# A change to a kernel

A Trainium2 kernel in raw Bass. Each change is traced through the code before it is run; then its result is given, and at the end why.

## The inputs

From the reference program:

~~~python
kernel_name = 'mk_lm_tower_d1_tok_ids512_r4_b3e938'
~~~

The reference program's inputs, by name, type and shape:

~~~text
x: int32 [32, 96]
L0_tok_emb: float32 [8000, 128]
L0_tok_Wq: float32 [128, 128]
L0_tok_bq: float32 [128]
L0_tok_Wk: float32 [128, 128]
L0_tok_bk: float32 [128]
L0_tok_Wv: float32 [128, 128]
L0_tok_bv: float32 [128]
L0_tok_attn_scale: float32 [128]
L0_tok_Wo: float32 [128, 128]
L0_tok_bo: float32 [128]
L0_tok_g1: float32 [128]
L0_tok_beta1: float32 [128]
L0_tok_W1: float32 [128, 512]
L0_tok_bf1: float32 [512]
L0_tok_W2: float32 [512, 128]
L0_tok_bf2: float32 [128]
L0_tok_g2: float32 [128]
L0_tok_beta2: float32 [128]
L0_attn_Wq: float32 [1024, 128]
L0_attn_Wk: float32 [1024, 128]
L0_attn_Wv: float32 [1024, 128]
L0_attn_Wo: float32 [128, 1024]
L0_ffn_ln1_g: float32 [128]
L0_ffn_ln1_b: float32 [128]
L0_ffn_Wr: float32 [128, 64]
L0_ffn_codebook: float32 [64, 64]
L0_ffn_W1: float32 [64, 128, 512]
L0_ffn_b1: float32 [64, 512]
L0_ffn_W2: float32 [64, 512, 128]
L0_ffn_b2: float32 [64, 128]
L0_ffn_Ws1: float32 [128, 256]
L0_ffn_bs1: float32 [256]
L0_ffn_Ws2: float32 [256, 128]
L0_ffn_bs2: float32 [128]
L0_ffn_ffln_g: float32 [128]
L0_ffn_ffln_b: float32 [128]
L0_ffn_Wf1: float32 [128, 512]
L0_ffn_bf1: float32 [512]
L0_ffn_Wf2: float32 [512, 128]
L0_ffn_bf2: float32 [128]
~~~

## The kernel

This version passes the check below. Parts that the changes do not touch are left out, as marked.

~~~python
from contextlib import ExitStack
import concourse.bass as bass
import numpy as np
from concourse import mybir
F32 = mybir.dt.float32
I32 = mybir.dt.int32
U32 = mybir.dt.uint32
ACT = mybir.ActivationFunctionType
ALU = mybir.AluOpType
AX = mybir.AxisListType
B, N, D = 32, 96, 128
G = 2
PAIRS = B // G
TN = G * N
# ... lines 15 to 17 left out
E, DR, TOPK, DSH = 64, 64, 2, 256
# ... lines 19 to 21 left out
MAXT = -(-((T * TOPK - E) // TILE + E) // RING) * RING
RESULT_LOADS = ((0, 1), (1, 2), (2, PAIRS))
TABN = E * T
# ... lines 25 to 28 left out
CPB = QM // CQ
CH = G * CPB
# ... lines 31 to 44 left out
def wait(eng, sem, value, most=None):
    if known(value):
        if most is not None:
            value = min(value, most)
        if value <= 0:
            return
    eng.wait_ge(sem, value)
# ... lines 52 to 65 left out
def at(n, k, stage, *which):
    p = n - k
    if not known(p) or 0 <= p < PAIRS:
        stage(p, *which)
def program(nc, io, out):
    with ExitStack() as ctx:
        def sb(name, shape, dt=F32):
            return ctx.enter_context(nc.sbuf_tensor(name, shape, dt))
# ... lines 74 to 83 left out
        iota_e = sb("iota_e", [128, E])
# ... lines 85 to 87 left out
        x1bT = sb("x1bT", [D, TN])
# ... lines 89 to 95 left out
        w2 = sb("w2", [D, FC, D])
        spread = sb("spread", [128, PAIRS * G * TOPK * D])
        raw = spread[:, 0:4 * H * D].rearrange("p (a n) -> p a n", a=4)
        mh = sb("mh", [D, H * D])
        vo = sb("vo", [D, H * D])
        wr = sb("wr", [D, DR])
        cbT = sb("cbT", [DR, E])
        ws1 = sb("ws1", [D, DSH])
        ws2 = sb("ws2", [D, SC2, D])
        wf1 = sb("wf1", [D, DFF])
        wf2 = sb("wf2", [D, FC, D])
        cols = sb("cols", [D, 11 + FC + SC2 + FC])
        bq, bk, ascale = cols[:, 0:1], cols[:, 1:2], cols[:, 2:3]
        ln1_g, ln1_b, ffln_g, ffln_b = (cols[:, i:i + 1] for i in range(3, 7))
        bv, g1, beta1, bf2 = (cols[:, i:i + 1] for i in range(7, 11))
        bf1 = cols[:, 11:11 + FC]
        bs1 = cols[:, 11 + FC:11 + FC + SC2]
        fbf1 = cols[:, 11 + FC + SC2:]
        apad = sb("apad", [D, 64])
        neghalf = sb("neghalf", [N, 2 * G])
        bs2q = sb("bs2q", [N, D])
        tok_i = sb("tok_i", [N, B], I32)
        tok_f = sb("tok_f", [N, B])
        neg_f = sb("neg_f", [N, B])
        eidx = sb("eidx", [N, B], I32)
        choice = sb("choice", [N, B * TOPK], I32)
        res = sb("res", [N, PAIRS, G, D])
        hall = sb("hall", [D, PAIRS, TN])
        gaps = sb("gaps", [N, PAIRS * G])
        gap_e = sb("gap_e", [N, PAIRS * G])
        wts = sb("wts", [N, PAIRS, G * TOPK])
        tid_now = sb("tid_now", [N, G * TOPK], I32)
        slot_now = sb("slot_now", [N, G * TOPK], I32)
        hm = sb("hm", [N, G, D])
# ... lines 130 to 136 stand in the diff
        p1 = sb("p1", [128, SPLIT, N])
        p1T = sb("p1T", [N, G, N])
        x1 = sb("x1", [N, G, D])
        x1h = sb("x1h", [N, G, D])
        x1T = sb("x1T", [D, TN])
        hid = sb("hid", [D, FC, TN])
        xg = sb("xg", [N, G, D])
        h0 = sb("h0", [N, G, D])
        xa = sb("xa", [N, G, D])
        xaT = sb("xaT", [D, TN])
        gT = sb("gT", [D, H, TN])
        vv = sb("vv", [N, G, H * D])
        pr_all = sb("pr", [128, G * H, N])
        pr = pr_all[0:N, :, :]
        sentinel = pr_all[:, :, :].rearrange("p a n -> p (a n)").bitcast(I32)
        prT = sb("prT", [N, G * H, N])
        mx2 = sb("mx2", [N, G * H])
        es2 = sb("es2", [N, G * H])
        rs2 = sb("rs2", [N, G * H])
        h1n = sb("h1n", [N, G, D])
        tn = sb("tn", [N, G, D])
        rT = sb("rT", [DR, TN])
        top = sb("top", [N, G, 8])
        topi = sb("topi", [N, G, 8], U32)
        topf = sb("topf", [N, G * TOPK])
        oh = sb("oh", [N, G, TOPK, E])
        ohs = sb("ohs", [N, G, E])
        cums = sb("cums", [N, G, E])
        cum = cums[:, 0, :]
        rjunk = sb("rjunk", [N, G * TOPK, E])
        rank = sb("rank", [N, G * TOPK])
        slotf = sb("slotf", [N, G * TOPK])
        stat = {n: sb("stat_" + n, [N, G, 6]) for n in ("x1", "x2", "h0", "h1")}
        mv = {n: sb("mv_" + n, [N, G, 2]) for n in ("x1", "x2", "h0", "h1")}
        rstd = {n: sb("rstd_" + n, [N, G]) for n in ("x1", "x2", "h0")}
        ve = {n: sb("ve_" + n, [N, G]) for n in ("x1", "x2", "h0")}
        ve_h = sb("ve_h", [N, 2 * G])
        rstd_h = sb("rstd_h", [N, 2 * G])
        cntf = sb("cntf", [MAXT, E])
        cnti = sb("cnti", [MAXT, E], I32)
        ntf = sb("ntf", [MAXT, E])
        tend = sb("tend", [MAXT, E])
        le = sb("le", [MAXT, E])
        lejunk = sb("lejunk", [MAXT, E])
        tcol = sb("tcol", [MAXT, 8])
        ui = sb("ui", [MAXT, 1], I32)
        tinfo = sb("tinfo", [MAXT, 4])
        ttab = sb("ttab", [1, MAXT + 3], I32)
        trow = sb("trow", [MAXT, 1], I32)
        idrows = sb("idrows", [MAXT, TILE], I32)
        idf = sb("idf", [MAXT, TILE])
        wbuf = sb("wbuf", [D, RING, WCOLS])
        b2buf = sb("b2buf", [TILE, RING, D])
        iall = sb("iall", [TILE, MAXT], I32)
        igather = sb("igather", [TILE, RING], I32)
        iscatter = sb("iscatter", [TILE, RING], I32)
        hrow = [sb(f"hrow{r}", [TILE, D]) for r in range(RING)]
        hbT = sb("hbT", [D, 2, TILE])
        act_h = sb("act_h", [D, 2, DFF])
        eo = [sb(f"eo{r}", [TILE, D]) for r in range(RING)]
        tbuf = sb("tbuf", [D, 2, CW])
        ring = [tbuf[:, 0, :], tbuf[:, 1, :], spread[:, 4 * H * D:4 * H * D + CW],
                wbuf[:, :, :].rearrange("p a n -> p (a n)")[:, 0:CW]]
        er = spread[0:N, :].rearrange("p (a g k d) -> p a g k d", a=PAIRS, g=G, k=TOPK)
        wl = sb("wl", [N, G * TOPK])
        sh = sb("sh", [D, SC2, TN])
        of = sb("of", [N, G, D])
        hm1, hm2, rh, rh2, fn, fT, fh = x1, xs, x1h, xg, xa, xT, hid
        fstat, fmv, fve, frstd = stat["x1"], mv["x1"], ve["x1"], rstd["x1"]
# ... lines 206 to 214 stand in the diff
        p_rank = p_ranks.rearrange("p (g n) -> p g n", g=G)
        p_o = b_o[0:N, 0:G * D].rearrange("p (g n) -> p g n", g=G)
        s = {n: ctx.enter_context(nc.semaphore("s_" + n)) for n in [
            "ids", "ld_a", "ld_b", "late", "consts", "gate", "pool_c", "tab_init", "setup_mm", "setup",
            "raw_mm", "raw_ev", "emb0", "emb1", "emb2", "xs", "kept", "xs_t", "xT", "qk", "qk_ev", "add", "tanh", "score",
            "nmax", "exp1", "p1t", "p1T", "vp", "vp_ev", "att", "x1", "x1h", "x1_t", "x1T", "x1bT", "f", "f_ev", "y2",
            "x2", "h0_rows", "xa", "xa_t", "xaT", "hg", "hg_ev", "hv", "hv_ev", "s2", "s2_ev", "exp2", "rs2", "pn",
            "t2", "t2_ev", "o_init", "o", "h1n", "res", "tn", "tn_t", "hT", "r", "rT", "lg", "routed", "gap",
            "oh", "rank_ps", "rank", "slot", "tid", "scat", "tn_st", "gap_e", "wts", "chain",
            *[f"{m}_{n}" for m in ("var", "rstd") for n in ("x1", "x2", "h0", "h1")],
            "cnt", "tinfo", "trow", "ttab", "idrows", "idf", "ids_t", "iall", "cg", "cs",
            *[f"{n}{r}" for n in ("w", "h", "st") for r in range(RING)],
            "tr", "hbT", "g1", "silu", "g2", "eo",
            *[f"er{i}" for i in range(len(RESULT_LOADS))], "sh_ps", "sh", "ys", "fve", "frstd", "fn", "fT_ps",
            "fT", "f1", "fa", "f2", "of", "out"]}
        s_w, s_h, s_st = ([s[f"{n}{r}"] for r in range(RING)] for n in ("w", "h", "st"))
        BANK_S = [big[1], big[0], big[2], big[0]]
        BANK_T = [big[1], big[2], big[0], big[2]]
        BANK_G = [big[0], big[1], big[2], big[0]]
        BANK_V = [big[1], big[2], big[0], big[1]]
        block = ctx.enter_context(nc.Block())
        def gate(eng, sem, value):
            eng.wait_ge(sem, value)
            eng.sem_inc(s["gate"], 1)
        def turns_less(eng, n):
            at = MAXT + n
            return eng.value_load(ttab[0:1, at:at + 1], min_val=T * TOPK // TILE // RING - n,
                                  max_val=MAXT // RING - n)
        def pair_of(t, p):
            return t[:, bass.ds(p, 1), :, :].rearrange("p a g d -> p (a g) d")
        @block.sync
        def _(sp):
            def load(dst, src, sem):
                sp.dma_start(dst, src).then_inc(sem, 16)
# ... lines 249 to 273 left out
            def store_tokens(p):
                gate(sp, s["tn"], p + 1)
                rows = tok_dram[bass.ds(p * TN * TOPK, TN * TOPK), :]
# ... lines 277 to 284 left out
            def load_tile(u, r, again=True):
# ... lines 286 to 288 left out
                e = sp.value_load(ttab[0:1, bass.ds(t, 1)], min_val=0, max_val=E - 1)
# ... lines 290 to 299 left out
            for i, (first, past) in enumerate(RESULT_LOADS):
                sp.dma_start(er[:, first:past, :, :, :].rearrange("n a g k d -> n (a g) (k d)"),
                             eo_dram[first * TN * TOPK:past * TN * TOPK, :].rearrange(
# ... lines 303 to 313 left out
        def _(pool):
# ... lines 315 to 333 left out
            pool.iota(iota_e[:, :], [[1, E]], base=0, channel_multiplier=0,
# ... lines 335 to 342 left out
                pool.tensor_copy(pair_of(res, p), xs[:, :, :]).then_inc(s["kept"], 1)
            def root(p, n):
                pool.wait_ge(s["var_" + n], p + 1)
                pool.tensor_tensor(rstd[n][:, :], ve[n][:, :], neghalf[:, 0:G], ALU.pow)\
                    .then_inc(s["rstd_" + n], 1)
            def roots_h1(p):
                pool.wait_ge(s["var_h1"], p + 1)
                pool.tensor_tensor(rstd_h[:, :], ve_h[:, :], neghalf[:, :], ALU.pow).then_inc(s["rstd_h1"], 1)
            def normalise(p, k):
                pool.wait_ge(s["rs2"], 4 * p + k + 1)
                v = pr[:, 4 * k:4 * k + 4, :]
                pool.tensor_tensor(v, v, rs2[:, 4 * k:4 * k + 4].unsqueeze(2).to_broadcast([N, 4, N]),
                                   ALU.mult).then_inc(s["pn"], 1)
            def take_ids(p):
                if known(p) and p == 0:
                    pool.wait_ge(s["tab_init"], 16)
                if not (known(p) and p == 0):
                    gate(pool, s["scat"], p * 16 * G * TOPK)
                pool.tensor_copy(tid_now[:, :], choice[:, bass.ds(p * G * TOPK, G * TOPK)]).then_inc(s["tid"], 1)
                gate(pool, s["slot"], p + 1)
                gate(pool, s["tid"], p + 1)
            def scatter_ids(p, g):
                for k in range(TOPK):
                    j = g * TOPK + k
                    pool.indirect_dma_start(
                        tab_dram, bass.IndirectOffsetOnAxis(ap=slot_now[:, j:j + 1].bitcast(U32), axis=0),
                        tid_now[:, j:j + 1], None, bounds_check=TABN - 1,
                        oob_is_err=False).then_inc(s["scat"], 16)
            def body(n):
                at(n, 2, root, "x2")
                at(n, 3, normalise, 1)
                at(n, 2, root, "h0")
                at(n, 3, normalise, 2)
                at(n, 3, normalise, 3)
# ... lines 377 to 386 stand in the diff
            pool.indirect_dma_start(
                idrows[:, :], None, tab_dram.rearrange("(a b) n -> a (b n)", b=TILE),
                bass.IndirectOffsetOnAxis(ap=trow[:, :].bitcast(U32), axis=0),
                bounds_check=TABN // TILE - 1, oob_is_err=False).then_inc(s["idrows"], 16)
            pool.wait_ge(s["ttab"], 1)
            turns = turns_less(pool, 0)
            pool.wait_ge(s["tn_st"], 16 * TOPK * PAIRS)
            def gather_tile(u, r, again=True):
                t = u * RING + r
                gate(pool, s["cg"], t + 1)
                if again:
                    gate(pool, s["tr"], t - RING + 1)
                pool.indirect_dma_start(
                    hrow[r][:, :], None, tok_dram,
                    bass.IndirectOffsetOnAxis(ap=igather[:, r:r + 1].bitcast(U32), axis=0),
                    bounds_check=TOPK * T - 1, oob_is_err=False).then_inc(s_h[r], 16)
            def scatter_tile(u, r):
                t = u * RING + r
                gate(pool, s["cs"], t + 1)
                gate(pool, s["eo"], t + 1)
                pool.indirect_dma_start(
                    eo_dram, bass.IndirectOffsetOnAxis(ap=iscatter[:, r:r + 1].bitcast(U32), axis=0),
                    eo[r][:, :], None, bounds_check=TOPK * T - 1, oob_is_err=False).then_inc(s_st[r], 16)
            for r in range(RING):
                gather_tile(0, r, again=False)
            gather_tile(1, 0)
            gather_tile(1, 1)
            gather_tile(1, 2)
            scatter_tile(0, 0)
            gather_tile(1, 3)
            scatter_tile(0, 1)
            with pool.Fori(2, turns) as u:
                gather_tile(u, 0)
# ... lines 420 to 443 left out
        def _(act):
            act.preload_act_table(ACT.Exp)
            def tanh(p, c):
                act.wait_ge(s["add"], p * CH + c + 1)
                v = ring[c % TRING]
                act.activation(v, v, ACT.Tanh).then_inc(s["tanh"], 1)
            def xT_copy(p):
                act.wait_ge(s["xs_t"], p + 1)
                act.activation(xT[:, :], b_t[:, 0:TN], ACT.Identity).then_inc(s["xT"], 1)
# ... lines 453 to 457 left out
            def x1T_affine(p):
                act.wait_ge(s["x1_t"], p + 1)
                act.activation(x1T[:, :], b_t[:, 0:TN], ACT.Identity, bias=beta1, scale=g1).then_inc(s["x1T"], 1)
                act.activation(x1bT[:, :], b_t[:, 0:TN], ACT.Identity, bias=b1f2[:, :], scale=g1)\
                    .then_inc(s["x1bT"], 1)
            def relu(p, k):
                act.wait_ge(s["f"], 2 * p + k + 1)
                for j in range(2):
                    c = 2 * k + j
                    last = act.activation(hid[:, c, :], [big[2], big[1]][k][:, j * TN:(j + 1) * TN], ACT.Relu,
                                          bias=bf1[:, c:c + 1])
                last.then_inc(s["f_ev"], 1)
            def xaT_copy(p):
                act.wait_ge(s["xa_t"], p + 1)
                act.activation(xaT[:, :], b_t[:, 0:TN], ACT.Identity).then_inc(s["xaT"], 1)
            def g_copy(p, k):
                act.wait_ge(s["hg"], 4 * p + k + 1)
                act.activation(gT[:, 2 * k:2 * k + 2, :].rearrange("p a n -> p (a n)"),
                               BANK_G[k][:, 0:2 * TN], ACT.Identity).then_inc(s["hg_ev"], 1)
# ... lines 477 to 490 left out
            def hT_affine(p):
                act.wait_ge(s["tn_t"], p + 1)
                act.activation(hall[:, bass.ds(p, 1), :].rearrange("p a n -> p (a n)"), b_t[:, 0:TN],
                               ACT.Identity, bias=ln1_b, scale=ln1_g).then_inc(s["hT"], 1)
            def rT_copy(p):
                act.wait_ge(s["r"], p + 1)
                act.activation(rT[:, :], p_rT, ACT.Identity).then_inc(s["rT"], 1)
# ... lines 498 to 575 left out
            def silu_shared(p):
                act.wait_ge(s["sh_ps"], p + 1)
                for c in range(SC2):
                    last = act.activation(sh[:, c, :], b_t[:, c * TN:(c + 1) * TN], ACT.Silu,
                                          bias=bs1[:, c:c + 1])
                last.then_inc(s["sh"], 1)
            def silu_last(p):
                for c in range(FC):
                    if c % 2 == 0:
                        act.wait_ge(s["f1"], 2 * p + c // 2 + 1)
                    act.activation(fh[:, c, :], big[c // 2][:, (c % 2) * TN:(c % 2 + 1) * TN],
                                   ACT.Silu, bias=fbf1[:, c:c + 1]).then_inc(s["fa"], 1)
            def f_affine(p):
                act.wait_ge(s["fT_ps"], p + 1)
                act.activation(fT[:, :], b_o[:, 0:TN], ACT.Identity, bias=ffln_b, scale=ffln_g)\
# ... lines 591 to 601 left out
            silu_last(PAIRS - 2)
            f_affine(PAIRS - 1)
            silu_last(PAIRS - 1)
        @block.vector
        def _(dve):
            class Chain:
                count, base, first = 0, None, 0
                def __init__(self, links):
                    self.links = links
                def link(self, ins):
                    self.count += 1
                    ins.then_inc(s["chain"], 1)
                def now(self):
                    return self.count if self.base is None else self.base + self.count
                def wait(self):
                    dve.wait_ge(s["chain"], self.now())
                def gate(self):
                    gate(dve, s["chain"], self.now())
                def enter(self, n):
                    self.start, self.first = self.count, n
                def at(self, n):
                    self.base = n * self.links + (self.start - self.first * self.links)
                    self.count = 0
                def leave(self, n):
                    assert self.count == self.links, self.count
                    self.base, self.count = None, self.start + (n - self.first) * self.links
            ch = Chain(DVE_LINKS)
            dve.wait_ge(s["ids"], 16)
            ch.link(dve.tensor_copy(tok_f[:, :], tok_i[:, :]))
            ch.wait()
            ch.link(dve.tensor_scalar(neg_f[:, :], tok_f[:, :], 0.0, float(VOCAB), ALU.is_lt, ALU.mult))
            ch.wait()
            ch.link(dve.tensor_tensor(tok_f[:, :], tok_f[:, :], neg_f[:, :], ALU.add))
            ch.wait()
# ... lines 636 to 655 stand in the diff
                    kv.unsqueeze(1).unsqueeze(1).to_broadcast([D, SPLIT * QG, CQ, N]), ALU.add)\
                    .then_inc(s["add"], 1)
            def x_rows(p):
                if known(p) and p == 0:
                    dve.wait_ge(s["emb0"], 16 * G)
                elif known(p) and p <= 2:
                    dve.wait_ge(s["emb1"], 16 * G * 2)
                else:
                    dve.wait_ge(s["emb2"], 16 * G * (PAIRS - 3))
                wait(dve, s["xs_t"], p)
                wait(dve, s["kept"], p)
                dve.scalar_tensor_tensor(xs[:, :, :], pair_of(res, p), float(np.float32(D) ** np.float32(0.5)),
                                         pe_rows[:, :].unsqueeze(1).to_broadcast([N, G, D]),
                                         ALU.mult, ALU.add).then_inc(s["xs"], 1)
            def setup(p):
                if not (known(p) and p == 0):
                    return
                dve.wait_ge(s["setup_mm"], 1)
                dve.wait_ge(s["ld_b"], 16 * (2 + len(ROWS)))
                dve.tensor_scalar(bs2q[:, :], row["bs2"][:, :], SHARED, None, ALU.mult)
                dve.tensor_copy(wvo[:, :], big[0][:, 0:D])
                ch.link(dve.tensor_tensor(v_bias[:, :], big[0][0:N, D:2 * D], row["bo"][:, :], ALU.add))
                gate(dve, s["chain"], ch.now())
                dve.sem_inc(s["setup"], 1)
            def products(p):
                if not (known(p) and p == 0):
                    return
                for i in range(4):
                    dve.wait_ge(s["raw_mm"], i + 1)
                    bank = [big[0], big[1], big[2], b_o][i]
                    dst = (mh if i < 2 else vo)[:, (i % 2) * 512:(i % 2 + 1) * 512]
                    if i < 2:
                        dve.tensor_scalar(dst, bank[:, :], -SCALE, None, ALU.mult).then_inc(s["raw_ev"], 1)
                    else:
                        dve.tensor_copy(dst, bank[:, :]).then_inc(s["raw_ev"], 1)
            def v_rows(p):
                dve.wait_ge(s["vp"], p + 1)
                wait(dve, s["att"], p)
                dve.tensor_tensor(vrow[:, :, 0:D], p_vp, v_bias[:, :].unsqueeze(1).to_broadcast([N, G, D]),
                                  ALU.add).then_inc(s["vp_ev"], 1)
            def softmax1_max(p):
                dve.wait_ge(s["score"], CH * (p + 1))
# ... lines 698 to 719 left out
            def x1_rows(p):
# ... lines 721 to 724 left out
                for g in range(G):
                    last = dve.scalar_tensor_tensor(x1[:, g, :], p_att[:, g, 0:D], rsum[:, g:g + 1],
                                                    pair_of(res, p)[:, g, :], ALU.mult, ALU.add)
                last.then_inc(s["x1"], 1)
                dve.wait_ge(s["x1"], p + 1)
                variance(p, "x1", x1)
            def x1_norm(p):
                dve.wait_ge(s["rstd_x1"], p + 1)
                for g in range(G):
                    last = dve.tensor_scalar(x1h[:, g, :], x1[:, g, :], mv["x1"][:, g, 0:1], rstd["x1"][:, g:g + 1],
                                             ALU.subtract, ALU.mult)
                last.then_inc(s["x1h"], 1)
            def x2_rows(p):
                dve.wait_ge(s["y2"], p + 1)
                variance(p, "x2", p_y)
                for g in range(G):
                    last = dve.scalar_tensor_tensor(xg[:, g, :], p_y[:, g, :], mv["x2"][:, g, 0:1],
                                                    row["g2"][:, :], ALU.subtract, ALU.mult)
                last.then_inc(s["x2"], 1)
            def x2_norm(p):
                dve.wait_ge(s["rstd_x2"], p + 1)
                dve.wait_ge(s["x2"], p + 1)
                wait(dve, s["o_init"], p)
                for g in range(G):
                    last = dve.scalar_tensor_tensor(h0[:, g, :], xg[:, g, :], rstd["x2"][:, g:g + 1],
# ... lines 750 to 772 left out
            def h1_stats(p):
# ... lines 774 to 788 left out
            def route(p):
                gate(dve, s["lg"], p + 1)
                for g in range(G):
                    last = dve.max(top[:, g, :], p_lg[:, g, :])
                ch.link(last)
                ch.gate()
                for g in range(G):
                    last = dve.max_index(topi[:, g, :], top[:, g, :], p_lg[:, g, :])
# ... lines 797 to 799 left out
            def one_hot(p):
# ... lines 801 to 803 left out
                ch.link(dve.tensor_tensor(
                    oh[:, :, :, :].rearrange("p g k e -> p (g k) e"),
                    iota_e[0:N, :].unsqueeze(1).to_broadcast([N, G * TOPK, E]),
                    topf[:, :].unsqueeze(2).to_broadcast([N, G * TOPK, E]), ALU.is_equal))
# ... lines 808 to 811 left out
            def ranks(p):
                gate(dve, s["rank_ps"], p + 1)
                for g in range(G):
                    for k in range(TOPK):
                        j = g * TOPK + k
                        last = dve.tensor_tensor_reduce(rjunk[:, j, :], p_rank[:, g, :], oh[:, g, k, :], 1.0, 0.0,
                                                        ALU.mult, ALU.add, rank[:, j:j + 1])
                last.then_inc(s["rank"], 1)
                dve.tensor_tensor(cums[:, 0, :], cums[:, 1, :], ohs[:, 1, :], ALU.add)
                dve.wait_ge(s["rank"], p + 1)
                ch.link(dve.scalar_tensor_tensor(slotf[:, :], topf[:, :], float(T), rank[:, :], ALU.mult, ALU.add))
                wait(dve, s["scat"], p * 16 * G * TOPK)
                ch.wait()
                dve.tensor_scalar(slot_now[:, :], slotf[:, :], 1.0, None, ALU.mult).then_inc(s["slot"], 1)
            def body(n):
                at(n, 0, add, 2)
                at(n, 1, softmax1_max)
                at(n, 2, x2_rows)
                at(n, 3, mask_max, 3)
                at(n, 3, inv_sums, 1)
                at(n, 0, add, 3)
                at(n, 1, p1T_copy)
                at(n, 2, x2_norm)
                at(n, 3, inv_sums, 2)
                at(n, 0, add, 4)
                at(n, 0, setup)
                at(n, 2, xa_norm)
                at(n, 3, inv_sums, 3)
                at(n, 4, route)
                at(n, 0, add, 5)
                at(n, -1, x_rows)
                at(n, 1, x1_rows)
                at(n, 4, one_hot)
                at(n, 0, add, 6)
                at(n, 1, x1_norm)
# ... lines 847 to 857 stand in the diff
                at(n, 3, h1_norm)
                at(n, 2, mask_max, 2)
            in_turns(dve, body, ch)
            dve.wait_ge(s["cnt"], 1)
            ch.link(dve.tensor_scalar(cnti[:, :], b_t[0:MAXT, 0:E], float(TILE - 1), None, ALU.add))
            ch.wait()
            ch.link(dve.tensor_scalar(cnti[:, :], cnti[:, :], TILE.bit_length() - 1, None, ALU.logical_shift_right))
            ch.wait()
            ch.link(dve.tensor_copy(ntf[:, :], cnti[:, :]))
            ch.link(dve.memset(cntf[:, :], 1.0))
            ch.wait()
            ch.link(dve.tensor_tensor_scan(tend[:, :], cntf[:, :], ntf[:, :], 0.0, ALU.mult, ALU.add))
            ch.wait()
            ch.link(dve.tensor_scalar(le[:, :], tend[:, :], iota_t[0:MAXT, 0:1], None, ALU.is_le))
            ch.wait()
            ch.link(dve.tensor_reduce(tcol[:, 0:1], le[:, :], AX.X, ALU.add))
            ch.link(dve.tensor_tensor_reduce(lejunk[:, :], le[:, :], ntf[:, :], 1.0, 0.0, ALU.mult, ALU.add,
                                             tcol[:, 1:2]))
            ch.wait()
            ch.link(dve.tensor_scalar(tinfo[:, 0:1], tcol[:, 0:1], float(E - 1), None, ALU.min))
            ch.link(dve.tensor_tensor(tcol[:, 2:3], iota_t[0:MAXT, 0:1], tcol[:, 1:2], ALU.subtract))
            ch.link(dve.tensor_scalar(ui[:, :], tend[:, E - 1:E], float(RING - 1), 1.0 / RING, ALU.add, ALU.mult))
            ch.wait()
            ch.link(dve.scalar_tensor_tensor(tcol[:, 3:4], tinfo[:, 0:1], float(T // TILE), tcol[:, 2:3],
                                             ALU.mult, ALU.add))
            ch.wait()
            dve.tensor_scalar(trow[:, :], tcol[:, 3:4], float(TABN // TILE - 1), None, ALU.min)
            ch.link(dve.tensor_copy(tcol[:, 5:6], ui[:, :]))
            ch.wait()
            ch.link(dve.scalar_tensor_tensor(tcol[:, 6:7], tcol[:, 5:6], float(-RING), tend[:, E - 1:E],
                                             ALU.mult, ALU.add))
            ch.wait()
            ch.link(dve.tensor_scalar(tcol[:, 7:8], tcol[:, 6:7], float(-RING), None, ALU.is_le))
            ch.wait()
# ... lines 892 to 896 left out
            dve.tensor_copy(ttab[0:1, :], b_y[0:1, 0:MAXT + 3]).then_inc(s["ttab"], 1)
# ... lines 898 to 915 left out
            def eo_copy(u, r):
# ... lines 917 to 920 left out
                dve.tensor_tensor(eo[r][:, :], [b_s, b_qk][r % 2][:, 0:D], b2buf[:, r, :], ALU.add)\
# ... lines 922 to 975 left out
            def output(p):
# ... lines 977 to 980 left out
                for g in range(G):
                    last = dve.tensor_tensor(of[:, g, :], [b_s, b_qk][g][0:N, 0:D], rh[:, g, :], ALU.add)
# ... lines 983 to 990 left out
            keep_rh(1)
            ch2.enter(2)
            with dve.Fori(2, PAIRS - 1) as p:
                ch2.at(p)
                mixture(p)
                output(p - 1)
                keep_rh(p)
            ch2.leave(PAIRS - 1)
            mixture(PAIRS - 1)
            output(PAIRS - 2)
            keep_rh(PAIRS - 1)
            output(PAIRS - 1)
        @block.tensor
        def _(pe):
            pe.wait_ge(s["ld_a"], 16 * 5)
            def score(p, c):
                if c == 0:
                    if known(p) and p == 0:
                        pe.wait_ge(s["consts"], 1)
                    wait(pe, s["exp1"], p)
                pe.wait_ge(s["tanh"], p * CH + c + 1)
                g, cc = c // CPB, c % CPB
                t = ring[c % TRING].rearrange("p (s a m n) -> p s a m n", s=SPLIT, a=QG, m=CQ)
                for m in range(CQ):
                    line = QM * g + CQ * cc + m
                    for a in range(QG):
                        last = pe.matmul(b_s[32 * a:32 * a + 32, 0:SPLIT * N], apad[:, 31 - line:63 - line],
                                         t[:, :, a, m, :], start=(line == 0), stop=(line == G * QM - 1))
                last.then_inc(s["score"], 1)
            def xs_turn(p):
                pe.wait_ge(s["xs"], p + 1)
                for g in range(G):
                    last = pe.transpose(b_t[:, g * N:(g + 1) * N], xs[:, g, :], ident[0:N, 0:N])
# ... lines 1024 to 1030 stand in the diff
            def setup(p):
                if not (known(p) and p == 0):
                    return
                pe.wait_ge(s["ld_b"], 16 * (2 + len(ROWS)))
                pe.matmul(big[0][:, 0:D], wvT[:, :], wo[:, :], start=True, stop=True)
                pe.matmul(big[0][0:N, D:2 * D], bv_all[:, :], wo[:, :], start=True, stop=True)\
                    .then_inc(s["setup_mm"], 1)
            def v_rows(p):
# ... lines 1039 to 1045 stand in the diff
            def products(p):
                if not (known(p) and p == 0):
                    return
                pe.wait_ge(s["late"], 16 * 14)
                pe.wait_ge(s["vp_ev"], 1)
                for i in range(4):
                    bank = [big[0], big[1], big[2], b_o][i]
                    for j in range(4):
                        h = (i % 2) * 4 + j
                        a, b = (1, 0) if i < 2 else (2, 3)
                        last = pe.matmul(bank[:, j * D:(j + 1) * D], raw[:, a, h * D:(h + 1) * D],
                                         raw[:, b, h * D:(h + 1) * D], start=True, stop=True)
                    last.then_inc(s["raw_mm"], 1)
            def p1_turn(p):
                pe.wait_ge(s["exp1"], p + 1)
                wait(pe, s["hT"], p - 2)
                for x in range(SPLIT):
                    last = pe.transpose(b_t[0:N, x * 128:(x + 1) * 128], p1[:, x, :], ident[:, :])
                last.then_inc(s["p1t"], 1)
            def attend1(p):
                pe.wait_ge(s["p1T"], p + 1)
                pe.wait_ge(s["vp_ev"], p + 1)
                wait(pe, s["x2"], p)
                for g in range(G):
                    last = pe.matmul(p_att[:, g, :], p1T[:, g, :], vrow[:, g, :], start=True, stop=True)
                last.then_inc(s["att"], 1)
            def x1_turn(p):
                pe.wait_ge(s["x1h"], p + 1)
                wait(pe, s["xT"], p + 3, PAIRS)
                for g in range(G):
                    last = pe.transpose(b_t[:, g * N:(g + 1) * N], x1h[:, g, :], ident[0:N, 0:N])
                last.then_inc(s["x1_t"], 1)
            def ffn1(p, k):
                if k == 0:
                    pe.wait_ge(s["x1T"], p + 1)
                    if known(p) and p == 0:
                        pe.wait_ge(s["raw_ev"], 4)
                    wait(pe, s["hv_ev"], 4 * p - 2)
                else:
                    wait(pe, s["s2_ev"], 4 * p - 3)
                for j in range(2):
                    c = 2 * k + j
                    last = pe.matmul([big[2], big[1]][k][:, j * TN:(j + 1) * TN], w1[:, c * D:(c + 1) * D],
                                     x1T[:, :], start=True, stop=True)
                last.then_inc(s["f"], 1)
# ... lines 1091 to 1096 stand in the diff
                    pe.matmul(p_y[:, g, :], x1bT[:, g * N:(g + 1) * N], ident[:, :], start=True, stop=False)
                    for c in range(FC):
                        last = pe.matmul(p_y[:, g, :], hid[:, c, g * N:(g + 1) * N], w2[:, c, :],
                                         start=False, stop=(c == FC - 1))
                last.then_inc(s["y2"], 1)
            def xa_turn(p):
                pe.wait_ge(s["xa"], p + 1)
                for g in range(G):
                    last = pe.transpose(b_t[:, g * N:(g + 1) * N], xa[:, g, :], ident[0:N, 0:N])
                last.then_inc(s["xa_t"], 1)
            def heads_g(p, k):
                if k == 0:
                    pe.wait_ge(s["xaT"], p + 1)
                    wait(pe, s["t2_ev"], 4 * p - 1)
                elif k == 1:
                    wait(pe, s["hv_ev"], 4 * p)
                elif k == 2:
                    wait(pe, s["t2_ev"], 4 * p)
                else:
                    pe.wait_ge(s["hg_ev"], 4 * p + 1)
                for j in range(2):
                    h = 2 * k + j
                    last = pe.matmul(BANK_G[k][:, j * TN:(j + 1) * TN], mh[:, h * D:(h + 1) * D],
                                     xaT[:, :], start=True, stop=True)
                last.then_inc(s["hg"], 1)
            def heads_v(p, k):
                if k < 3:
                    pe.wait_ge(s["hg_ev"], 4 * p + 2 + k)
                else:
                    pe.wait_ge(s["t2_ev"], 4 * p + 1)
                g = k // 2
                pe.matmul(BANK_V[k][0:N, :], xaT[:, g * N:(g + 1) * N],
                          vo[:, (k % 2) * 512:(k % 2 + 1) * 512], start=True, stop=True).then_inc(s["hv"], 1)
            def scores(p, k):
# ... lines 1131 to 1137 left out
                else:
                    pe.wait_ge(s["s2_ev"], 4 * p + 2)
                g = k // 2
                h = (k % 2) * 4
                pe.matmul(BANK_S[k][0:N, 0:4 * N], xaT[:, g * N:(g + 1) * N], gT[:, h:h + 4, g * N:(g + 1) * N],
                          start=True, stop=True).then_inc(s["s2"], 1)
            def pr_turn(p, k):
                if k == 0:
                    wait(pe, s["f_ev"], 2 * p + 4, 2 * PAIRS)
                else:
                    pe.wait_ge(s["s2_ev"], [0, 4 * p + 3, 4 * p + 4, 4 * p + 4][k])
                    if k == 3:
                        pe.wait_ge(s["t2_ev"], 4 * p + 2)
                pe.wait_ge(s["pn"], 4 * p + k + 1)
                for j in range(4):
                    last = pe.transpose(BANK_T[k][0:N, j * N:(j + 1) * N], pr[:, 4 * k + j, :], ident[0:N, 0:N])
                last.then_inc(s["t2"], 1)
            def o_begin(p):
                wait(pe, s["res"], p)
                pe.matmul(b_o[0:N, 0:G * D], ident[0:N, 0:N], h0[:, :, :].rearrange("p g d -> p (g d)"),
                          start=True, stop=False).then_inc(s["o_init"], 1)
            def attend2(p, k):
                pe.wait_ge(s["t2_ev"], 4 * p + k + 1)
                pe.wait_ge(s["hv_ev"], 4 * p + k + 1)
                g = k // 2
                for h in range((k % 2) * 4, (k % 2) * 4 + 4):
                    last = pe.matmul(p_o[:, g, :], prT[:, g * H + h, :], vv[:, g, h * D:(h + 1) * D],
                                     start=False, stop=(k == 3 and h == H - 1))
                if k == 3:
                    last.then_inc(s["o"], 1)
            def tn_turn(p):
                pe.wait_ge(s["tn"], p + 1)
                for g in range(G):
                    last = pe.transpose(b_t[:, g * N:(g + 1) * N], tn[:, g, :], ident[0:N, 0:N])
# ... lines 1172 to 1178 stand in the diff
                pe.wait_ge(s["rT"], p + 1)
                for g in range(G):
                    last = pe.matmul(p_lg[:, g, :], rT[:, g * N:(g + 1) * N], cbT[:, :], start=True, stop=True)
# ... lines 1182 to 1188 stand in the diff
            def body(n):
                at(n, 3, scores, 3)
                at(n, 3, pr_turn, 0)
                at(n, 3, o_begin)
                at(n, 4, tn_turn)
                at(n, 0, score, 0)
                at(n, 1, p1_turn)
                at(n, 3, pr_turn, 1)
# ... lines 1197 to 1231 stand in the diff
                at(n, 2, scores, 2)
                at(n, 1, ffn2)
                at(n, 0, score, 7)
            in_turns(pe, body)
            pe.wait_ge(s["slot"], PAIRS)
            pe.matmul(b_t[0:MAXT, 0:E], ones[:, 0:MAXT], cum, start=True, stop=True).then_inc(s["cnt"], 1)
            pe.wait_ge(s["tinfo"], 1)
            pe.matmul(b_y[0:1, 0:MAXT], tinfo[:, 0:1], ident[0:MAXT, 0:MAXT], start=True, stop=True)
            for i in range(3):
                last = pe.matmul(b_y[0:1, MAXT + i:MAXT + i + 1], tinfo[:, 1 + i:2 + i],
                                 ident[0:MAXT, 0:1], start=True, stop=True)
            last.then_inc(s["trow"], 1)
            pe.wait_ge(s["idf"], 1)
            pe.transpose(b_o[:, 0:MAXT], idf[:, :], ident[0:MAXT, 0:MAXT]).then_inc(s["ids_t"], 1)
            pe.wait_ge(s["ttab"], 1)
            turns = turns_less(pe, 0)
            def tile_turn(u, r):
                t = u * RING + r
                if not (isinstance(t, int) and t == 0):
                    pe.wait_ge(s["hbT"], t)
                pe.wait_ge(s_h[r], 16 * (u + 1))
                pe.transpose(b_t[:, 0:TILE], hrow[r][:, :], ident[:, :]).then_inc(s["tr"], 1)
            def expert1(u, r):
                t = u * RING + r
                pe.wait_ge(s["hbT"], t + 1)
                pe.wait_ge(s_w[r], 32 * (u + 1))
                for c in range(FC):
                    last = pe.matmul(big[r % 2][:, c * TILE:(c + 1) * TILE], wbuf[:, r, c * D:(c + 1) * D],
                                     hbT[:, r % 2, :], start=True, stop=True)
                last.then_inc(s["g1"], 1)
            def expert2(u, r, before):
                t = u * RING + r
                pe.wait_ge(s["silu"], t + 1)
                if r:
# ... lines 1266 to 1269 left out
                o = [b_s, b_qk][r % 2][:, 0:D]
# ... lines 1271 to 1292 left out
            def shared1(p):
                if not (isinstance(p, int) and p == 0):
                    pe.wait_ge(s["sh"], p)
                for c in range(SC2):
                    last = pe.matmul(b_t[:, c * TN:(c + 1) * TN], ws1[:, c * D:(c + 1) * D],
# ... lines 1298 to 1314 left out
            def last1(p):
# ... lines 1316 to 1318 left out
                for c in range(FC):
                    last = pe.matmul(big[c // 2][:, (c % 2) * TN:(c % 2 + 1) * TN], wf1[:, c * D:(c + 1) * D],
# ... lines 1321 to 1323 left out
            def last2(p):
                if not (isinstance(p, int) and p == 0):
                    pe.wait_ge(s["of"], p)
                for c in range(FC):
                    pe.wait_ge(s["fa"], FC * p + c + 1)
                    for g in range(G):
                        last = pe.matmul([b_s, b_qk][g][0:N, 0:D], fh[:, c, g * N:(g + 1) * N], wf2[:, c, :],
# ... lines 1331 to 1351 left out
def _inputs(inputs):
# ... lines 1353 to 1371 left out
    w2 = f["L0_ffn_W2"].reshape(E, FC, D, D).transpose(0, 2, 1, 3).reshape(E, D, DFF)
    b1 = f["L0_ffn_b1"].reshape(E, FC, D).transpose(0, 2, 1)
# ... lines 1374 to 1395 left out
~~~

## The check

Each version is built for the chip and then run in the instruction-level simulator with its race detector on. The run must end, and the outputs must be finite and agree with the reference within bounds. A version can fail by a data race, a semaphore race, a deadlock, NaN or inf, wrong values, a read of memory that it has not written, or a refusal by the build. The simulator fills memory that was never written with NaN and refuses most reads of bytes that still belong to an earlier tile.

## Change 1, to the kernel above

~~~diff
--- before.py
+++ after.py
@@ -130,7 +130,7 @@
         xs = sb("xs", [N, G, D])
         xT = sb("xT", [D, TN])
         qT = sb("qT", [D, TN])
-        kT = sb("kT", [D, TN])
+        bqk = sb("bqk", [D, 1])
         vrow = sb("vrow", [N, G, VC])
         nmax = sb("nmax", [128, SPLIT])
         rsum = sb("rsum", [N, G])
@@ -206,9 +206,10 @@
         b_s, b_qk, b_o, b_t, b_y = ps("b_s"), ps("b_qk"), ps("b_o"), ps("b_t"), ps("b_y")
         big = [ps("big0"), ps("big1"), ps("big2")]
         p_score = b_s[:, 0:SPLIT * N].rearrange("p (s n) -> p s n", s=SPLIT)
-        p_vp = b_qk[0:N, 0:G * D].rearrange("p (g n) -> p g n", g=G)
-        p_rT = b_qk[0:DR, 0:TN]
-        p_lg = b_qk[0:N, 256:256 + G * E].rearrange("p (g e) -> p g e", g=G)
+        p_k = b_qk[:, TN:2 * TN]
+        p_vp = b_y[0:N, 0:G * D].rearrange("p (g n) -> p g n", g=G)
+        p_rT = b_y[0:DR, 0:TN]
+        p_lg = b_y[0:N, 288:288 + G * E].rearrange("p (g e) -> p g e", g=G)
         p_att = b_y[0:N, 0:G * VC].rearrange("p (g n) -> p g n", g=G)
         p_y = b_y[0:N, 0:G * D].rearrange("p (g n) -> p g n", g=G)
         p_ranks = b_y[0:N, 320:320 + G * E]
@@ -377,10 +378,10 @@
                 at(n, 5, scatter_ids, 1)
                 at(n, 1, root, "x1")
                 at(n, -1, keep_x)
+                at(n, 3, roots_h1)
+                at(n, 2, normalise, 0)
                 at(n, 4, take_ids)
                 at(n, 4, scatter_ids, 0)
-                at(n, 3, roots_h1)
-                at(n, 2, normalise, 0)
             in_turns(pool, body)
             pool.wait_ge(s["scat"], 16 * TOPK * B)
             pool.wait_ge(s["tinfo"], 1)
@@ -636,20 +637,20 @@
             dve.tensor_scalar(eidx[:, :], tok_f[:, :], 0.0, float(VOCAB - 1), ALU.max, ALU.min).then_inc(s["ids"], 1)
             dve.wait_ge(s["ld_a"], 16 * 5)
             dve.tensor_scalar(bv_all[:, :], ident[:, 0:N], 0.0, bv, ALU.mult, ALU.add)
+            dve.tensor_tensor(bqk[:, :], bq, bk, ALU.add)
             dve.tensor_tensor(b1f2[:, :], beta1, bf2, ALU.add)
             dve.wait_ge(s["pool_c"], 4)
             dve.tensor_copy(apad[:, 31:32], ascale).then_inc(s["consts"], 1)
             def qk_evac(p):
                 dve.wait_ge(s["qk"], p + 1)
                 wait(dve, s["add"], p * CH)
-                dve.tensor_scalar(qT[:, :], b_qk[:, 0:TN], bq, None, ALU.add)
-                dve.tensor_scalar(kT[:, :], b_qk[:, TN:2 * TN], bk, None, ALU.add).then_inc(s["qk_ev"], 1)
+                dve.tensor_scalar(qT[:, :], b_qk[:, 0:TN], bqk[:, :], None, ALU.add).then_inc(s["qk_ev"], 1)
                 dve.wait_ge(s["qk_ev"], p + 1)
             def add(p, c):
                 wait(dve, s["score"], p * CH + c - TRING + 1)
                 g, cc = c // CPB, c % CPB
                 qv = qT[:, g * N:(g + 1) * N].rearrange("p (x m) -> p x m", m=QM)[:, :, CQ * cc:CQ * cc + CQ]
-                kv = kT[:, g * N:(g + 1) * N]
+                kv = p_k[:, g * N:(g + 1) * N]
                 dve.tensor_tensor(
                     ring[c % TRING].rearrange("p (x m n) -> p x m n", m=CQ, n=N),
                     qv.unsqueeze(3).to_broadcast([D, SPLIT * QG, CQ, N]),
@@ -847,11 +848,11 @@
                 at(n, 0, v_rows)
                 at(n, 0, add, 7)
                 at(n, 2, mask_max, 0)
-                at(n, 4, ranks)
+                at(n, 0, products)
+                at(n, 3, h1_stats)
                 at(n, -1, qk_evac)
                 at(n, -1, add, 0)
-                at(n, 0, products)
-                at(n, 3, h1_stats)
+                at(n, 4, ranks)
                 at(n, 2, mask_max, 1)
                 at(n, -1, add, 1)
                 at(n, 2, inv_sums, 0)
@@ -1024,7 +1025,7 @@
                 last.then_inc(s["xs_t"], 1)
             def qk(p):
                 pe.wait_ge(s["xT"], p + 1)
-                wait(pe, s["vp_ev"], p)
+                wait(pe, s["add"], p * CH)
                 for i in range(2):
                     last = pe.matmul(b_qk[:, i * TN:(i + 1) * TN], wqk[:, i, :], xT[:, :], start=True, stop=True)
                 last.then_inc(s["qk"], 1)
@@ -1039,7 +1040,7 @@
                 if known(p) and p == 0:
                     pe.wait_ge(s["setup"], 1)
                 wait(pe, s["routed"], p - 3)
-                wait(pe, s["qk_ev"], p + 1)
+                wait(pe, s["x1"], p)
                 for g in range(G):
                     last = pe.matmul(p_vp[:, g, :], xT[:, g * N:(g + 1) * N], wvo[:, :], start=True, stop=True)
                 last.then_inc(s["vp"], 1)
@@ -1091,6 +1092,7 @@
             def ffn2(p):
                 pe.wait_ge(s["x1"], p + 1)
                 wait(pe, s["rank"], p - 2)
+                wait(pe, s["vp_ev"], p + 2, PAIRS)
                 pe.wait_ge(s["x1bT"], p + 1)
                 pe.wait_ge(s["f_ev"], 2 * p + 2)
                 for g in range(G):
@@ -1172,7 +1174,7 @@
                 last.then_inc(s["tn_t"], 1)
             def router(p):
                 pe.wait_ge(s["hT"], p + 1)
-                wait(pe, s["qk_ev"], p + 5, PAIRS)
+                wait(pe, s["x2"], p + 3, PAIRS)
                 pe.matmul(p_rT, wr[:, :], hall[:, bass.ds(p, 1), :].rearrange("p a n -> p (a n)"),
                           start=True, stop=True).then_inc(s["r"], 1)
             def logits(p):
@@ -1182,7 +1184,7 @@
                 last.then_inc(s["lg"], 1)
             def ranks(p):
                 pe.wait_ge(s["oh"], p + 1)
-                wait(pe, s["x1"], p + 4, PAIRS)
+                wait(pe, s["vp_ev"], p + 5, PAIRS)
                 pe.matmul(p_ranks, tri[:, :], ohs[:, :, :].rearrange("p g e -> p (g e)"), start=True, stop=False)
                 pe.matmul(p_ranks, ones[:, 0:N], cums[:, :, :].rearrange("p g e -> p (g e)"),
                           start=False, stop=True).then_inc(s["rank_ps"], 1)
@@ -1197,35 +1199,35 @@
                 at(n, 4, router)
                 at(n, 0, setup)
                 at(n, 0, score, 1)
+                at(n, 4, logits)
                 at(n, 1, attend1)
                 at(n, 3, pr_turn, 2)
                 at(n, 3, heads_v, 3)
                 at(n, 3, attend2, 0)
                 at(n, 2, xa_turn)
-                at(n, 4, logits)
                 at(n, 0, score, 2)
                 at(n, 3, pr_turn, 3)
                 at(n, 2, heads_g, 0)
                 at(n, 2, heads_g, 1)
                 at(n, 3, attend2, 1)
+                at(n, 0, score, 3)
                 at(n, 0, v_rows)
-                at(n, 0, score, 3)
                 at(n, -1, xs_turn)
                 at(n, 2, heads_g, 2)
                 at(n, 2, heads_g, 3)
                 at(n, 2, heads_v, 0)
                 at(n, 3, attend2, 2)
-                at(n, 4, ranks)
                 at(n, 1, x1_turn)
                 at(n, 0, score, 4)
                 at(n, 2, heads_v, 1)
                 at(n, 2, heads_v, 2)
                 at(n, 2, scores, 0)
-                at(n, -1, qk)
+                at(n, 4, ranks)
                 at(n, 3, attend2, 3)
                 at(n, 1, ffn1, 0)
                 at(n, 0, products)
                 at(n, 0, score, 5)
+                at(n, -1, qk)
                 at(n, 2, scores, 1)
                 at(n, 1, ffn1, 1)
                 at(n, 0, score, 6)
~~~

### Trace

1. The hunks in order.
- Buffers: `kT` goes and `bqk` [D,1] comes.
- PSUM views: `p_k` names columns TN:2TN of `b_qk`. `p_vp`, `p_rT` and `p_lg` move from `b_qk` to `b_y`, with `p_lg` at columns 288:416.
- Pool body: `roots_h1` and `normalise 0` go before `take_ids`.
- DVE start: `bqk = bq + bk`. `qk_evac` writes only `qT`, and `add` reads `p_k` from PSUM.
- DVE body: `products` and `h1_stats` go earlier, `ranks` goes after `add 0`.
- PE `qk` waits on `add` instead of `vp_ev`. `v_rows` waits on `x1` instead of `qk_ev`. `ffn2` gains a wait on `vp_ev`. `router` waits on `x2`, and `ranks` on `vp_ev`.
- PE body: `logits` goes before `attend1`, `v_rows` after `score 3`, `ranks` and `qk` later.

2. Arithmetic and operands. The sum was (q+bq)+(k+bk) and is now (q+bq+bk)+k, equal up to rounding. In `add`, `qv` lies in SBUF and `kv` in PSUM. The PSUM page of the Trainium skill allows a VectorE instruction one tensor input from PSUM, so the operands are legal. `bqk` is a per-partition scalar in SBUF, also legal. No printed line still names `kT`.

3. Is `bqk` written before it is read? It is issued after `dve.wait_ge(s["ld_a"], 16 * 5)`. Its reader waits on `s["qk"]`, which follows `xT`, which follows `xs`, an increment on a later DVE instruction in the same in-order queue. That chain orders the read.

4. Does `qk` overwrite `p_k` too early? At trip n it is `qk(n+1)`, waiting `add >= 8(n+1)` (the `CH` chunks are numbered 0 to 7). All eight adds of pair n have then read `p_k`. The `qT` read of `b_qk` precedes them on the same engine. For `qk(0)` the value is 0, and there is no earlier user. `b_qk` now holds only q and k in the body, so the wait covers it.

5. Can that wait deadlock? Before `qk`, PE has issued scores 0 to 5 of pair n. Add 7 waits for `score >= 8n + 8 - TRING`, which is at most 8n+6 for TRING of 2 or more; four ring entries are printed, though the constant is left out. On DVE, add 7 stands behind `x1_rows(n-1)`, fed by `attend1`, and `v_rows(n)`, fed by PE's `v_rows`. Both are earlier on PE than `qk`. No cycle shows.

6. The remaining DVE and Pool order. DVE now has `h1_stats(n-3)`, `qk_evac(n+1)`, `add 0`, `ranks(n-4)`. PE issues `ranks`, `attend2 3`, then `qk`, all before `ffn2`, which needs `rank`. Pool's `roots_h1` needs `var_h1` from the earlier `h1_stats`. `normalise(n-2, 0)` needs `inv_sums 0`, after DVE's `ranks`. DVE's `ranks` waits only on scatters of pair n-5, and `scatter_ids 1` for that pair stands before `root x1` in the Pool list. Nothing here waits in a circle.

7. `b_y` now has six writers in the body. PE order at trip n is `router(n-4)`, `logits(n-4)`, `attend1(n-1)`, `v_rows(n)`, `ranks(n-4)`, `ffn2(n-1)`. Each must follow the read of what came before, since the PSUM page says to guard by bank and quadrant, not by address. They are taken in turn.
- `router(n-4)` waits `x2 >= n-1`. `x2_rows(n-2)` has read `p_y`, last written by `ffn2(n-2)`. For n=4 this is `x2 >= 3`. For n=18 it is min(17,16)=16, and no later `ffn2` exists.
- `logits(n-4)` has `pe.wait_ge(s["rT"], p + 1)`, so ACT has copied `p_rT`.
- `v_rows(n)` waits `x1 >= n`, and `routed >= n-3`. Both earlier reads are done.
- `ranks(n-4)` waits `vp_ev >= n+1`, so `p_vp` of pair n has been read.
- `ffn2(n-1)` waits `rank >= n-3` and `vp_ev >= n+1`. Ranks of pair n-4 are read.

8. That leaves `attend1(n-1)`, just after `logits(n-4)`. The reader of the logits is DVE's `route(n-4)`: `gate(dve, s["lg"], p + 1)`, then `dve.max(top[:, g, :], p_lg[:, g, :])` and `dve.max_index(..., p_lg[:, g, :])`. Does `attend1` wait for that? Its lines are complete in print: `pe.wait_ge(s["p1T"], p + 1)`, `pe.wait_ge(s["vp_ev"], p + 1)`, `wait(pe, s["x2"], p)`. It does not wait on `routed`.

9. Could one of the three waits imply the route? Take n=4: `logits(0)`, then `attend1(3)`, with `route(0)` on DVE. The waits are `p1T >= 4`, `vp_ev >= 4`, `x2 >= 3`.
- `vp_ev` 4 comes from DVE `v_rows(3)` at trip 3, before `route(0)`.
- `x2` 3 comes from `x2_rows(2)`, third in DVE's trip 4.
- `p1T` 4 comes with `p1T_copy(3)`, seventh in DVE's trip 4.
- `route(0)` is fourteenth, after `add 4`, `setup`, `xa_norm` and `inv_sums 3`.

All three increments come from DVE steps earlier than the route, so none covers it. On PE, the instruction before `attend1` is the logits matmul whose increment releases the route. With `p1T` done, `attend1` may issue right after it. The first wait that covers the route is in `v_rows`, after `attend1`.

10. Do both touch the same bank and quadrants? `p_att` is `b_y[0:N, 0:G*VC]` and `p_lg` is `b_y[0:N, 288:416]`. The value of `VC` is left out, so columns may be disjoint. Partitions 0 to 95 and the bank are the same. The PSUM page states that a TensorE write and a VectorE read on one bank and quadrant at once raise the collision error even at disjoint columns. Before the change `p_lg` lay in `b_qk` and `attend1` wrote `b_y`, so the pair could not meet. The conflict recurs for n from 4 to 16.

11. Weighing. The biases, the PSUM reads of k, the other `b_y` handovers and the reordered queues hold. The unordered pair is `attend1(n-1)` writing `b_y` against `route(n-4)` reading `p_lg` from it, with no wait between them on any path printed. The lack of order is certain; an actual overlap in time depends on how early `p1T` is ready. A race detector going by order and bank should stop at this pair first, at the first trip with a route. The forecast is a data race in the form of a PSUM bank conflict, with a smaller chance that disjoint columns or lucky timing let it through.

Verdict before the run: it fails with a data race (chance of passing: 12 in 100).

### Result

The version failed with a data race.

~~~text
PsumBankConflict: PSUM bank conflict (core 0): DVE READ(b_y) and the earlier PE WRITE(b_y) both use PSUM bank 4, partitions 0-31, and nothing orders them: the earlier instruction is PE instruction #600 and engine DVE is only synchronized with PE instructions through #598.
Prior Instruction I-4332 :  PE Matmult out=[dt.float32@b_y_set+130:[[512, 96], [1, 130]]] in=[dt.float32@vrow_set+130:[[260, 96], [1, 130]], dt.float32@p1T_set+96:[[192, 96], [1, 96]]] start_tensor_calc=True stop_tensor_calc=True tile_size=(128, 128) tile_position=(0, 0)  update:S[s_att]++1
Current Instruction I-2368 : DVE Max out=[dt.float32@top_set:[[16, 96], [1, 8]]] in=[dt.float32@b_y_set+288:[[512, 96], [1, 64]]] 
~~~

## Trying a fix

Steps 8 to 10 found this. PE #600 is `attend1`'s second matmul, `b_y` column 130; DVE's Max reads `p_lg` at 288, same bank. Synchronization through #598 leaves `attend1` unordered against `route`. A wait on `routed` is missing, placed where it cannot deadlock.

~~~diff
--- before.py
+++ after.py
@@ -1066,4 +1066,5 @@
             def attend1(p):
                 pe.wait_ge(s["p1T"], p + 1)
+                wait(pe, s["routed"], p - 2)
                 pe.wait_ge(s["vp_ev"], p + 1)
                 wait(pe, s["x2"], p)
@@ -1201,5 +1202,4 @@
                 at(n, 0, score, 1)
                 at(n, 4, logits)
-                at(n, 1, attend1)
                 at(n, 3, pr_turn, 2)
                 at(n, 3, heads_v, 3)
@@ -1207,4 +1207,5 @@
                 at(n, 2, xa_turn)
                 at(n, 0, score, 2)
+                at(n, 1, attend1)
                 at(n, 3, pr_turn, 3)
                 at(n, 2, heads_g, 0)
~~~

At trip n, `attend1(n-1)` now waits for `routed` n-3, counting `route(n-4)`. It stands after `xa_turn`; `inv_sums 3`, also ahead of `route`, must finish before `pr_turn 3` anyway, so the wait adds no visible circle. `xa_turn` loses the direct `p1T` wait, but `xa` comes later in DVE order. The main risks are left-out ACT order and another hidden conflict in `b_y` or `b_qk`; passing is likely. Chance of passing: 77 in 100.

The patched version passed the check.

The passing run confirms the missing order; the patched version was not run on a chip. The patch cures the fault: `wait(pe, s["routed"], p - 2)` puts the logits' read before the write. Moving `attend1` was not tested apart from the wait. Where `routed` and `rs2` are incremented lies in left-out lines, so the order that the patch sets and the deadlock argument both lean on a likely reading, which the pass supports. The try did not weigh `add 4`, which also stands ahead of `route` on DVE: it waits for a score count of 8n + 5 - `TRING`, with `TRING` left out, and for `TRING` of 2 or more the scores 0 to 2 that now precede `attend1` are enough.

## Why change 1 failed

The deciding rule, on the PSUM page of the Trainium skill, guards by bank and quadrant, not by address. Before the change `attend1` also stood ahead of `logits` on PE, so the `lg` wait ordered `route` behind both; the new order lost that as the banks became one.

A run on the chip can go wrong: the page reports an error and wrong reads when such accesses overlap in time.

The trace in hindsight. Steps 8 to 10 decided it. The ordinals (third, seventh, fourteenth) and the range n from 4 to 16 recount correctly.

Step 6 is false in "waits only on scatters of pair n-5": `ranks` on DVE also has `gate(dve, s["rank_ps"], p + 1)`, a wait on `rank` and `ch.wait()`. The finding does not depend on it.

The result settles the doubt in step 10 over `VC`: the row step 260 over G = 2 gives 130, so the columns were disjoint and the checker objected all the same. Step 5 rested on the unprinted `TRING`, and step 6's claim of no circle partly on left-out bodies; the patched version's pass shows no deadlock in that order with the patch in place.

To carry over. When a PSUM view moves into a bank that other stages use, or such stages are reordered, list that bank's accesses in issue order. For each two accesses by different engines that share a quadrant of the bank, find the wait or chain of waits that orders them, even where columns are disjoint.
